# A change to a kernel

A Trainium2 kernel in Tile. Each change is traced through the code before it is run; then its result is given, and at the end why.

## The inputs

From the reference program:

~~~python
kernel_name = 'mk_adaln_attn_ffn_d2_seqx_r4_ca2e54'
~~~

The reference program's inputs, by name, type and shape:

~~~text
x: float32 [16, 256, 256]
fside_BxSxS_0: float32 [16, 256, 256]
itok_B_0_5: int32 [16]
itok_B_0_63: int32 [16]
condB_zX: float32 [16]
condB_zY: float32 [16]
condB_zR: float32 [16]
itok_B_0_15: int32 [16]
L0_cond_braak_embed: float32 [6, 256]
L0_attn_w_qkv: float32 [768, 256]
L0_attn_b_qkv: float32 [768]
L0_attn_w_out: float32 [256, 256]
L0_attn_b_out: float32 [256]
L0_cond2_W: float32 [64, 256, 256]
L0_cond2_b: float32 [64, 256]
L0_ffn_w_gate: float32 [704, 256]
L0_ffn_w_up: float32 [704, 256]
L0_ffn_w_down: float32 [256, 704]
L1_attn_g_norm: float32 [256]
L1_attn_W_qkv: float32 [256, 3072]
L1_attn_W_out: float32 [1024, 256]
L1_attn_pm: float32 [2, 16, 16, 64]
L1_cond2_fc1_w: float32 [1024, 256]
L1_cond2_fc1_b: float32 [1024]
L1_cond2_fc2_w: float32 [192, 1024]
L1_cond2_fc2_b: float32 [192]
L1_cond2_experts_w: float32 [16, 64, 1024]
L1_cond2_experts_b: float32 [16, 64]
L1_ffn_w_router: float32 [8, 256]
L1_ffn_W1: float32 [8, 1024, 256]
L1_ffn_b1: float32 [8, 1024]
L1_ffn_W2: float32 [8, 256, 1024]
L1_ffn_b2: float32 [8, 256]
L1_ffn_Ws1: float32 [1024, 256]
L1_ffn_bs1: float32 [1024]
L1_ffn_Ws2: float32 [256, 1024]
L1_ffn_bs2: float32 [256]
~~~

## The kernel

This version passes the check below. Parts that the changes do not touch are left out, as marked.

~~~python
import math
from contextlib import ExitStack
import numpy as np
import concourse.bacc as bacc
import concourse.bass as bass
import concourse.tile as tile
from concourse import mybir
from concourse.bass_utils import run_bass_kernel_spmd
from concourse.masks import make_causal_mask, make_identity
F32 = mybir.dt.float32
I32 = mybir.dt.int32
BF16 = mybir.dt.bfloat16
# ... lines 13 to 15 left out
P = 128
S = 256
D = 256
H = 16
DH0 = 16
DH1 = 64
PM = 16
FF0 = 704
FF1 = 1024
NE = 8
TOPK = 2
BLOCK = 16
NEG = -1e30
EPS = float(np.finfo(np.float32).eps)
OUT_SCALE = 1.0 / math.sqrt(1 + TOPK / NE)
TT = 256
# ... lines 32 to 35 left out
def mm(nc, out, pairs, start=True, stop=True):
    last = len(pairs) - 1
    for i, (lhsT, rhs) in enumerate(pairs):
# ... lines 39 to 44 left out
def setup(ctx, tc, a, n_batch):
    nc = tc.nc
    k = Ctx()
    k.nc, k.tc, k.a, k.B, k.turn, k.stream = nc, tc, a, n_batch, False, 0
    k.const = ctx.enter_context(tc.tile_pool(name="const", bufs=1))
# ... lines 50 to 76 stand in the diff
    k.idx = idx
    idxf = c.tile([64, 3, n_batch], F32, name="idxf")
# ... lines 79 to 83 left out
    k.n_tiles = (TOPK * n_batch * S + NE * (TT - 1)) // TT
    dram = ctx.enter_context(tc.tile_pool(name="dram", bufs=1, space=bass.MemoryType.DRAM))
# ... lines 86 to 89 left out
    k.xd = [dram.tile([S, D], F32, name=f"xd{b}") for b in range(n_batch)]
    return k
def transposed(k, dst, blocks):
    nc = k.nc
    for i in range(0, len(blocks), 4):
        group = blocks[i : i + 4]
        w = [math.prod(x.shape[1:]) for x in group]
        pt = bank(k).rearrange("p (i t) -> p i t", t=P)
# ... lines 98 to 100 left out
        while j < len(group):
            e = j
            while e < len(group) and w[e] == w[j]:
                e += 1
            copies(k)(dst[: w[j], i + j : i + e, :], pt[: w[j], j:e, :])
            j = e
class Op:
    def __init__(self, choices, outs, ins):
        self.choices, self.outs, self.ins = choices, outs, ins
COSTS = {"DVE": (0.15, 0.00105), "ACT": (0.16, 0.00083), "POOL": (0.30, 0.0016)}
HOP = 0.15
LANDING = 3.0
def is_ap(x):
# ... lines 114 to 119 stand in the diff
    def __getattr__(self, fn):
        call = getattr(self.engine, fn)
        def make(*args, **kw):
            aps = [x for x in args if is_ap(x)] + [v for n, v in kw.items() if is_ap(v) and n not in ("out", "accum_out")]
            outs = [kw[n] for n in ("out", "accum_out") if n in kw and is_ap(kw[n])]
            if "out" not in kw:
                outs.insert(0, aps.pop(0))
            return Op([(self.name, self.cost(fn, outs, aps), lambda: call(*args, **kw))], outs, aps)
        return make
    def cost(self, fn, outs, ins):
        if self.name == "SP":
# ... lines 131 to 142 stand in the diff
            each = 0.006
        return fixed + each * n + (0.3 if len(outs) > 1 else 0)
def weave(streams):
    free, written, read, rings = {}, {}, {}, {}
    names = lambda aps: [x.tensor.name for x in aps]
    def ready(op, engine):
        t = 0.0
        for n in names(op.ins):
            when, by = written.get(n, (0.0, engine))
            t = max(t, when + (HOP if by != engine else 0.0))
        for x in op.outs:
            n = x.tensor.name
            before = [written.get(n), read.get(n)]
            ring = rings.get(getattr(x.tensor, "tag", None), [])
            if n not in ring and ring:
                bufs = x.tensor.bufs or x.tensor.tag_meta.bufs
                if len(ring) >= bufs:
                    before += [written.get(ring[-bufs]), read.get(ring[-bufs])]
            for p in before:
                if p:
                    t = max(t, p[0] + (HOP if p[1] != engine else 0.0))
        return t
    def issue(op, choice, start):
        engine, cost, call = choice
        free[engine] = start + cost
        end = start + cost + (LANDING if engine == "SP" else 0.0)
        for n in names(op.ins):
            if end > read.get(n, (0.0, engine))[0]:
                read[n] = (end, engine)
        for x in op.outs:
            n, tag = x.tensor.name, getattr(x.tensor, "tag", None)
            written[n] = (end, engine)
# ... lines 175 to 204 stand in the diff
    last = len(pairs) - 1
    for i, (lhsT, rhs) in enumerate(pairs):
        yield g.pe.matmul(out, lhsT, rhs, start=start and i == 0, stop=stop and i == last)
def copy_(g, dst, src):
    a, v = g.act.copy(dst, src), g.dve.tensor_copy(dst, src)
    return Op(a.choices + v.choices, a.outs, a.ins)
def woven(k):
    nc, tc = k.nc, k.tc
    with ExitStack() as ctx:
        g = Stages()
        g.k, g.a, g.B, g.ident = k, k.a, k.B, k.ident
        g.pe, g.dve, g.act = Unit("PE", nc.tensor), Unit("DVE", nc.vector), Unit("ACT", nc.scalar)
        g.pool, g.sp = Unit("POOL", nc.gpsimd), Unit("SP", nc.sync)
        pool = lambda name, bufs, **kw: ctx.enter_context(tc.tile_pool(name=name, bufs=bufs, **kw))
        g.w = pool("w", 1)
# ... lines 220 to 229 stand in the diff
def row_of(g, src, which, b):
    i = g.k.nc.sync.value_load(g.k.idx[0:1, which, b : b + 1], min_val=0, max_val=src.shape[0] - 1)
# ... lines 232 to 239 stand in the diff
    g.wqkv, op = load(g, g.w, "wqkv0", [P, 2, 3 * D], a["w_qkv0"])
    yield op
    g.bqkv, op = load(g, g.w, "bqkv0", [P, 3 * D], a["L0_attn_b_qkv"].unsqueeze(0).to_broadcast([P, 3 * D]))
    yield op
    for name in ("cos0", "sin0", "nsin0"):
        t, op = load(g, g.w, name, [P, 2, DH0 // 2], a[name])
        setattr(g, name, t)
        yield op
    g.bout, op = load(g, g.w, "bout0", [P, D], a["L0_attn_b_out"].unsqueeze(0).to_broadcast([P, D]))
    yield op
    g.wout0, op = load(g, g.w, "wout0", [P, 2, D], a["w_out0"])
    yield op
    g.heads = []
    for name, fill in (("qpad", 0.0), ("kpad", 1.0), ("vpad", 1.0)):
        t = g.w.tile([P, 2, H, 2 * DH0], F32, name=name)
        yield g.pool.memset(t, 0.0)
        if fill:
            yield g.pool.memset(t[:, :, :, DH0 : DH0 + 1], fill)
        g.heads.append(t)
    for b in range(g.B):
        x = g.x[b]
# ... lines 261 to 269 stand in the diff
    g.x[b] = g.xp.tile([P, 2, D], F32, name="x", tag="x")
    xT = g.a_.tile([P, 2, S], F32, name="xT", tag="xT", bufs=2)
    fT = g.a_.tile([P, 2, S], F32, name="fT", tag="fT")
    f = g.a_.tile([P, 2, D], F32, name="f", tag="f")
    e = g.a_.tile([P, D], F32, name="emb", tag="emb")
    g.io[b] = xT, fT, f, e
    yield g.sp.dma_start(out=xT, in_=a["xT"][b])
    yield g.sp.dma_start(out=fT, in_=a["fT"][b])
    yield g.sp.dma_start(out=e, in_=row_of(g, a["L0_cond_braak_embed"], 0, b))
    yield g.sp.dma_start(out=f, in_=a["fside_BxSxS_0"][b].rearrange("(c p) d -> p c d", p=P))
    yield g.sp.dma_start(out=g.x[b], in_=a["x"][b].rearrange("(c p) d -> p c d", p=P))
def cross_attention(g, b):
    xT, fT, f, emb = g.io.pop(b)
    wide = lambda name: g.a_.tile([P, 2, S], F32, name=name, tag="aw", bufs=3)
    qT = wide("a_qT")
# ... lines 285 to 323 stand in the diff
        for r in range(2):
            yield g.dve.tensor_tensor(pairs(t1)[:, :, :, r], pairs(qk)[:, :, :, r], table(g.cos0), ALU.mult)
            sin = table(g.sin0 if r else g.nsin0)
            yield g.dve.tensor_tensor(pairs(t2)[:, :, :, r], pairs(qk)[:, :, :, 1 - r], sin, ALU.mult)
# ... lines 328 to 404 stand in the diff
    for st in range(2):
        yield g.pe.transpose(pt[:, st, :], oS[:, st * P : (st + 1) * P], g.ident)
    heads = pt.rearrange("p s (j d) -> p s j d", j=4)
    rinv = g.a_.tile([P, 2, 4], F32, name="b_rinv", tag="b_rinv", bufs=2)
# ... lines 409 to 414 stand in the diff
    yield from fetch_f(g, 0)
    yield from quant_weights(g)
    regions = NE * REGION * TT // (2 * g.B)
    for b in range(g.B):
        yield lambda b=b: g.done["A"] > b
        if b + 1 < g.B:
            yield from fetch_f(g, b + 1)
        yield from feed_forward0(g, b)
        for i in (2 * b, 2 * b + 1):
            rows = k.ysort[i * regions : (i + 1) * regions, :].rearrange("(p r) d -> p r d", p=P)
            yield g.sp.dma_start(out=rows, in_=k.zero.unsqueeze(1).to_broadcast([P, regions // P, D]))
        g.done["F"] = b + 1
def fetch_f(g, b):
    wc = g.f_.tile([P, 2, D], F32, name="wc", tag="wc", bufs=2)
    bc = g.f_.tile([P, D], F32, name="bc", tag="bc", bufs=2)
    which = g.k.nc.sync.value_load(g.k.idx[0:1, 1, b : b + 1], min_val=0, max_val=63)
# ... lines 431 to 438 stand in the diff
    wide = lambda t: t.unsqueeze(2).to_broadcast([rows, nb, BLOCK])
    tile_ = lambda tag: g.f_.tile([P, FF0], F32, name=tag, tag=tag)[:rows, :n]
    small = lambda tag: g.f_.tile([P, FF0 // BLOCK], F32, name=tag, tag=tag)[:rows, :nb]
    amax, unit, inv, scl = small("q_amax"), small("q_unit"), small("q_inv"), small("q_scl")
    yield g.dve.tensor_reduce(amax, blk(src), AX.X, ALU.max, apply_absolute_value=True)
# ... lines 444 to 448 left out
    yield g.act.activation(big, xn, AF.Copy, scale=MAGIC / 1.5)
# ... lines 450 to 454 left out
def transposed_f(g, dst, blocks):
# ... lines 456 to 462 stand in the diff
        full = n if w[-1] == w[0] else n - 1
# ... lines 464 to 469 stand in the diff
    g.upT = g.w.tile([P, 2, FF0], F32, name="upT")
    g.downT = g.w.tile([P, 6, D], F32, name="downT")
    for name, dst in (("L0_ffn_w_gate", g.gateT), ("L0_ffn_w_up", g.upT)):
        for r in range(0, FF0, 2 * P):
            raw = g.f_.tile([P, 2, D], F32, name="raw", tag="wide", bufs=3)
            both = FF0 - r >= 2 * P
            rows = P if both else FF0 - r - P
            for i in range(2):
                n = min(P, FF0 - r - i * P)
                yield g.sp.dma_start(out=raw[:n, i, :], in_=a[name][r + i * P : r + i * P + n, :])
            if both:
                flat = raw.rearrange("p i d -> p (i d)")
                yield from quantize(g, flat, flat, 2 * D)
# ... lines 483 to 494 stand in the diff
        yield from quantize(g, raw, raw, FF0)
        blocks = [raw[:, i : min(i + P, FF0)] for i in range(0, FF0, P)]
        yield from transposed_f(g, g.downT[:, :, r * P : (r + 1) * P], blocks)
def feed_forward0(g, b):
    x, (wc, bc) = g.x[b], g.wc.pop(b)
    wide = lambda name: g.f_.tile([P, 2, S], F32, name=name, tag="wide", bufs=3)
    quarters = [(c, st) for c in range(2) for st in range(2)]
    tok = lambda st: slice(st * P, (st + 1) * P)
# ... lines 503 to 513 stand in the diff
    yield from transposed_f(g, flat(yT), [y[:, st, c * P : (c + 1) * P] for c, st in quarters])
    half = FF0 // 2
    for st in range(2):
# ... lines 517 to 542 stand in the diff
    yield op
    g.z = []
    for n in ("condB_zX", "condB_zY", "condB_zR"):
        t, op = load(g, g.w, n, [P, g.B], a[n].unsqueeze(0).to_broadcast([P, g.B]))
        g.z.append(t)
        yield op
    g.gn, op = load(g, g.w, "g", [P, 2], a["g"])
    yield op
    g.cos1, op = load(g, g.w, "cos1", [P, S], a["cos1"])
# ... lines 552 to 561 stand in the diff
    g.keys = []
    for n in range(4):
        pmk = tile_l(g, [P, 2, 4 * PM], "pmk", 2)
        yield g.sp.dma_start(out=pmk, in_=a["pmk"][:, n])
        t = g.w.tile([P, 2, 2, PM + P], F32, name=f"keys{n}")
        for j in range(4):
            rows = row32(j, 32)
            src = pmk[rows, :, j * PM : (j + 1) * PM]
            yield g.pool.tensor_copy(t[rows, :, :, 0:PM], src.unsqueeze(2).to_broadcast([32, 2, 2, PM]))
        g.keys.append(t)
    g.mhalf = g.w.tile([P, 2], F32, name="mhalf")
    yield g.pool.memset(g.mhalf, -0.5)
# ... lines 574 to 586 stand in the diff
    yield g.pool.tensor_tensor(lx[:, :, 1 : D - 1], y[:, :, 0 : D - 2], y[:, :, 2:D], ALU.add)
# ... lines 588 to 590 left out
    yield g.dve.scalar_tensor_tensor(u, y, zr, u, ALU.mult, ALU.mult)
# ... lines 592 to 597 stand in the diff
    yield g.dve.tensor_scalar(ms, ms, 1.0 / D, EPS, ALU.mult, ALU.add)
    yield g.pool.tensor_tensor(ms, ms, g.mhalf, ALU.pow)
# ... lines 600 to 706 stand in the diff
    with ExitStack() as ctx:
        k.ps = ctx.enter_context(tc.tile_pool(name="ps", bufs=4, space=bass.MemoryType.PSUM))
        keep = ctx.enter_context(tc.tile_pool(name="moe_keep", bufs=1))
        k.xs = keep.tile([P, NT, D], F32, name="xs")
        for b in range(B):
            nc.sync.dma_start(out=k.xs[:, 2 * b : 2 * b + 2, :], in_=k.xd[b].rearrange("(s p) d -> p s d", p=P))
        k.hp = ctx.enter_context(tc.tile_pool(name="moe_h", bufs=2))
        k.p2 = ctx.enter_context(tc.tile_pool(name="moe_p2", bufs=2))
        k.yT = keep.tile([P, 2, B * S], F32, name="yT")
# ... lines 716 to 742 left out
def shared_block(k, r, w1, w2, blk):
    nc = k.nc
    gT = k.p2.tile([NE + 1, 512], F32, name="gT", tag="gT")
    pt = bank(k)
# ... lines 747 to 749 left out
    hT = k.hp.tile([P, 8, 512], F32, name="hT", tag="hT")
# ... lines 751 to 758 left out
    for t4 in range(4):
        t = 4 * blk + t4
        po = bank(k)[:, :D]
        pairs = [(hT[:, f, t4 * P : (t4 + 1) * P], w2[:, f, :]) for f in range(8)]
# ... lines 763 to 766 left out
def expert_tile(k, pool, r, t):
    nc, a = k.nc, k.a
    own = k.p2.tile([P, 10], F32, name="own_b1", tag="own_b1")
# ... lines 770 to 786 left out
    hT = k.p2.tile([P, 8, TT], F32, name="ehT", tag="ehT")
# ... lines 788 to 791 left out
    po = bank(k).rearrange("p (s d) -> p s d", s=2)
# ... lines 793 to 812 left out
def routing_state(k, keep):
    nc = k.nc
    NT = 2 * k.B
# ... lines 816 to 819 left out
    r.rank = keep.tile([P, NT, NE], F32, name="rank")
# ... lines 821 to 825 left out
    nc.gpsimd.affine_select(
        out=r.earlier,
        in_=r.earlier,
        compare_op=ALU.is_gt,
        fill=0.0,
        base=0,
        pattern=[[1, P]],
        channel_multiplier=-1,
    )
    r.all = keep.tile([P, P], BF16, name="all_ones")
    nc.gpsimd.memset(r.all, 1.0)
    r.base = keep.tile([P, NE], F32, name="region0")
# ... lines 838 to 842 left out
def route(k, r, pool, logits, t0, n):
# ... lines 844 to 846 left out
    st = pool.tile([P, n], F32, name="r_st", tag="r_st")
# ... lines 848 to 854 left out
    other, own = p.unsqueeze(2).to_broadcast(wide), p.unsqueeze(3).to_broadcast(wide)
# ... lines 856 to 877 left out
    rank = r.rank[:, t0 : t0 + n, :]
    nc.vector.tensor_copy(rank, pr)
    pos = pool.tile([P, TOPK, n], F32, name="r_pos", tag="r_pos")
    at = pool.tile([P, n, NE], F32, name="r_at", tag="r_at")
# ... lines 882 to 887 left out
    for t in range(n):
        pt = bank(k)[:, :D]
        tok = slice((t0 + t) * P, (t0 + t + 1) * P)
# ... lines 891 to 920 left out
    nc.gpsimd.iota(idx, pattern=[[1, n]], base=0, channel_multiplier=0)
# ... lines 922 to 932 left out
    nc.gpsimd.iota(ids, pattern=[[1, NE]], base=0, channel_multiplier=0)
# ... lines 934 to 962 left out
def conditioned(k, keep, r):
    nc, tc, a = k.nc, k.tc, k.a
    B, NT = k.B, 2 * k.B
    with ExitStack() as ctx:
        w = ctx.enter_context(tc.tile_pool(name="c2_w", bufs=1))
        p2 = ctx.enter_context(tc.tile_pool(name="c2_p2", bufs=2))
# ... lines 969 to 981 left out
        pb = bank(k)
        mm(nc, pb[64:128, :B], [(expb, k.onehot[0:16, 2, :])])
        nc.vector.tensor_copy(bias2[64:128, :], pb[64:128, :B])
        own = []
# ... lines 986 to 989 left out
        for blk in range(NT // 4):
# ... lines 991 to 996 left out
            xT = p2.tile([P, 2, 512], F32, name="g_xT", tag="g_xT")
# ... lines 998 to 1002 left out
            hT = k.hp.tile([P, 8, 512], F32, name="hT", tag="hT")
# ... lines 1004 to 1007 left out
            py = bank(k)
            mm(nc, py, [(fc2[:, f, :], hT[:, f, :]) for f in range(8)])
            nc.vector.tensor_scalar(k.yT[:, 0, blk * 512 : (blk + 1) * 512], py, fc2b, None, ALU.add)
            for i in range(2):
                b = 2 * blk + i
                py = bank(k)[:, :S]
# ... lines 1014 to 1016 left out
            for t4 in range(4):
                tok = slice(blk * 512 + t4 * P, blk * 512 + (t4 + 1) * P)
# ... lines 1019 to 1051 left out
def laid_out(i):
    a = {}
    same = (
        "x fside_BxSxS_0 itok_B_0_5 itok_B_0_63 itok_B_0_15 condB_zX condB_zY condB_zR L0_cond_braak_embed "
        "L0_attn_b_qkv L0_attn_b_out L0_cond2_b L0_ffn_w_gate L0_ffn_w_up L0_ffn_w_down L1_cond2_experts_b"
    )
# ... lines 1058 to 1071 left out
    pm = i["L1_attn_pm"]
    pmk = np.zeros((4, DH1 // 2, 4, 2, 4, PM), pm.dtype)
    keys = pm[0].reshape(4, 4, PM, DH1 // 2, 2)
# ... lines 1075 to 1077 left out
    pmv = np.zeros((8, PM, 2, 8, DH1), pm.dtype)
# ... lines 1079 to 1088 left out
    both = lambda e, s: np.concatenate([i[e], i[s][None]], 0)
# ... lines 1090 to 1108 left out
~~~

## The check

Each version is built for the chip and then run in the instruction-level simulator with its race detector on. The run must end, and the outputs must be finite and agree with the reference within bounds. A version can fail by a data race, a semaphore race, a deadlock, NaN or inf, wrong values, a read of memory that it has not written, or a refusal by the build. The simulator fills memory that was never written with NaN and refuses most reads of bytes that still belong to an earlier tile. Tile gives a tile its slot at its first write; tiles of one tag take their slots in the order in which the code first writes them, while other ready work may be reordered; a deadlock over slots is found when the kernel is built.

## Change 1, to the kernel above

~~~diff
--- before.py
+++ after.py
@@ -50,27 +50,8 @@
     c = k.const
     k.ident = c.tile([P, P], F32, name="ident")
     make_identity(nc, k.ident)
-    mask = c.tile([P, P], F32, name="mask")
-    make_causal_mask(nc, mask, mask_val=NEG)
-    k.identb = c.tile([P, P], BF16, name="identb")
-    k.later = c.tile([P, 2, 3, P], BF16, name="later")
-    k.later1 = c.tile([P, PM + P], BF16, name="later1")
-    nc.vector.tensor_copy(k.identb, k.ident)
-    nc.gpsimd.memset(k.later, 0.0)
-    nc.gpsimd.memset(k.later1, 0.0)
-    nc.vector.tensor_copy(k.later1[:, PM:], mask)
-    for i in (0, 2):
-        nc.vector.tensor_copy(k.later[:, 0, i, :], mask)
-        nc.gpsimd.affine_select(
-            out=k.later[:, 1, i, :],
-            in_=k.later[:, 1, i, :],
-            compare_op=ALU.is_ge,
-            fill=NEG,
-            base=0,
-            pattern=[[1, P]],
-            channel_multiplier=-1,
-        )
-    k.later = k.later.rearrange("p m i w -> p m (i w)")
+    k.mask = c.tile([P, P], F32, name="mask")
+    make_causal_mask(nc, k.mask, mask_val=NEG)
     idx = c.tile([64, 3, n_batch], I32, name="idx")
     for i, name in enumerate(("itok_B_0_5", "itok_B_0_63", "itok_B_0_15")):
         nc.sync.dma_start(out=idx[:, i, :], in_=a[name].unsqueeze(0).to_broadcast([64, n_batch]))
@@ -114,6 +95,9 @@
     return hasattr(x, "tensor") and hasattr(x, "shape")
 def row_size(ap):
     return math.prod(ap.shape[1:])
+class Want:
+    def __init__(self, free, ins):
+        self.free, self.ins = free, ins
 class Unit:
     def __init__(self, name, engine):
         self.name, self.engine = name, engine
@@ -131,12 +115,12 @@
             return 0.06
         if self.name == "PE":
             if fn == "transpose":
-                return 0.12
+                return 0.15
             lhsT, rhs = ins
             fp32 = 4 if rhs.dtype == F32 else 1
             rows, cols, n = lhsT.shape[0], row_size(lhsT), row_size(rhs)
             side = (2 if rows <= 32 else 1) * (3 if cols <= 32 else 2 if cols <= 64 else 1)
-            return max((2 if fp32 == 4 else 1) * cols / 2400, fp32 * n / 2400 / side) + 0.01
+            return max((2 if fp32 == 4 else 1) * cols / 2070, fp32 * n / 2070 / side) + 0.01
         fixed, each = COSTS[self.name]
         n = max(row_size(x) for x in outs[:1] + ins)
         if fn == "reciprocal":
@@ -175,30 +159,44 @@
             if tag is not None and n not in rings.setdefault(tag, []):
                 rings[tag].append(n)
         call()
-    waiting = [[s, None] for s in streams]
+    def least(want):
+        return min(want.free, key=lambda x: ready(Op([], [x], []), "PE"))
+    waiting = [[s, None, None] for s in streams]
     while waiting:
-        best = None
+        best, moved = None, False
         for rank, w in enumerate(waiting):
             while w[1] is None or (callable(w[1]) and w[1]()):
+                moved = True
                 try:
-                    w[1] = next(w[0])
+                    w[1], w[2] = w[0].send(w[2]), None
                 except StopIteration:
                     w[0] = None
                     break
             if w[0] is None or callable(w[1]):
                 continue
-            for c in w[1].choices:
-                start = max(ready(w[1], c[0]), free.get(c[0], 0.0))
-                key = (start + (c[1] if len(w[1].choices) > 1 else 0.0) * 0.0, rank, c[1])
+            if isinstance(w[1], Want):
+                if not w[1].free:
+                    continue
+                op = Op([("PE", 0.0, None)], [least(w[1])], w[1].ins)
+            else:
+                op = w[1]
+            for c in op.choices:
+                start = max(ready(op, c[0]), free.get(c[0], 0.0))
+                key = (start, rank, c[1])
                 if best is None or key < best[0]:
                     best = (key, w, c, start)
         waiting = [w for w in waiting if w[0] is not None]
-        if best is None:
-            assert not waiting, "all streams wait"
-            break
-        _, w, c, start = best
-        issue(w[1], c, start)
-        w[1] = None
+        if best is not None:
+            _, w, c, start = best
+            if isinstance(w[1], Want):
+                w[2] = least(w[1])
+                w[1].free.remove(w[2])
+            else:
+                issue(w[1], c, start)
+            w[1] = None
+        else:
+            assert moved, "all streams wait"
+PAIRS = 2
 class Stages:
     pass
 def mm_(g, out, pairs, start=True, stop=True):
@@ -220,10 +218,13 @@
         g.xp = pool("x", 5)
         g.a_, g.f_, g.l_ = pool("sa", 1), pool("sf", 1), pool("sl", 1)
         space = bass.MemoryType.PSUM
-        g.psa, g.psf, g.psl = pool("psa", 2, space=space), pool("psf", 1, space=space), pool("psl", 3, space=space)
-        g.x, g.io, g.done = {}, {}, {"A": 0, "F": 0, "L": 0}
+        psum = pool("psum", 1, space=space)
+        g.pairs = [psum.tile([P, 2, 512], F32, name=f"pair{i}") for i in range(PAIRS)]
+        g.singles = [psum.tile([P, 512], F32, name=f"single{i}") for i in range(8 - 2 * PAIRS)]
+        g.live, g.kT = {}, {}
+        g.x, g.io, g.done = {}, {}, {"A": 0, "M": 0, "E": 0, "F": 0, "P": 0, "G": 0, "V": 0, "L": 0}
         with tc.manual_schedule():
-            weave([stage_l(g), stage_f(g), stage_a(g)])
+            weave([stage_a(g), stage_e(g), stage_f(g), stage_p(g), stage_g(g), stage_v(g)])
 def load(g, pool, name, shape, src):
     t = pool.tile(shape, F32, name=name)
     return t, g.sp.dma_start(out=t, in_=src)
@@ -232,8 +233,10 @@
     return src[bass.ds(i, 1)].to_broadcast([P, D])
 def tile_a(g, n, name, bufs=1, tag=None):
     return g.a_.tile([P, n], F32, name=name, tag=tag or name, bufs=bufs)
-def bank2(g):
-    return g.psa.tile([P, 2, 512], F32, name="a2", tag="a2")
+def single(g, *ins):
+    return (yield Want(g.singles, ins))
+def pair(g, *ins):
+    return (yield Want(g.pairs, ins))
 def stage_a(g):
     k, a = g.k, g.a
     yield from fetch_a(g, 0)
@@ -261,9 +264,43 @@
         yield g.pool.tensor_tensor(x, x, g.bout.unsqueeze(1).to_broadcast([P, 2, D]), ALU.add)
         hT = yield from cross_attention(g, b)
         if b + 1 < g.B:
-            yield lambda b=b: b + 1 < g.done["L"] + 5
+            yield lambda: b + 1 < g.done["L"] + 5
             yield from fetch_a(g, b + 1)
-        yield from causal_attention(g, b, hT)
+        yield lambda: g.done["A"] == b
+        yield from project_heads(g, hT)
+        for n in range(4):
+            yield lambda: 4 * b + n < g.done["E"] + 2
+            g.kT[4 * b + n] = yield from heads_maximum(g, n)
+            g.done["M"] += 1
+def stage_e(g):
+    for b in range(g.B):
+        o = g.a_.tile([P, 2, D], F32, name="b_o", tag="b_o")
+        before = None
+        for n in range(5):
+            if n < 4:
+                yield lambda: g.done["M"] > 4 * b + n
+                kT, qS = g.kT.pop(4 * b + n), (yield from queries_transposed(g, n))
+                prob = [(yield from heads_exponential(g, 0, kT, qS))]
+            if n > 0:
+                yield from heads_values(g, n - 1, before, o)
+            if n < 4:
+                prob.append((yield from heads_exponential(g, 2, kT, qS)))
+                g.done["E"] += 1
+            before = prob
+        oT = g.a_.tile([P, 2, S], F32, name="b_oT", tag="b_oT")
+        both = yield from single(g, o)
+        pt = both.rearrange("p (c s) -> p c s", c=2)
+        for c in range(2):
+            for st in range(2):
+                yield g.pe.transpose(pt[:, c, st * P : (st + 1) * P], o[:, st, c * P : (c + 1) * P], g.ident)
+        yield copy_(g, oT, pt)
+        g.singles.append(both)
+        both = yield from single(g, oT)
+        pp = both.rearrange("p (s d) -> p s d", s=2)
+        for st in range(2):
+            yield from mm_(g, pp[:, st, :], [(oT[:, c, st * P : (st + 1) * P], g.wout0[:, c, :]) for c in range(2)])
+        yield g.dve.tensor_tensor(g.x[b], g.x[b], pp, ALU.add)
+        g.singles.append(both)
         g.done["A"] = b + 1
 def fetch_a(g, b):
     a = g.a
@@ -285,39 +322,46 @@
     yield g.pool.tensor_tensor(qT, xT, emb.unsqueeze(1).to_broadcast([P, 2, S]), ALU.add)
     e = wide("a_e")
     stat = tile_a(g, 4, "a_stat", 2)
-    sc = bank2(g)[:, :, :S]
+    two = yield from pair(g, qT, fT)
+    sc = two[:, :, :S]
     for st in range(2):
         yield from mm_(g, sc[:, st, :], [(qT[:, c, st * P : (st + 1) * P], fT[:, c, :]) for c in range(2)])
     yield g.dve.tensor_reduce(stat[:, 0:2], sc, AX.X, ALU.max, negate=True)
     for st in range(2):
         one = lambda i: stat[:, i + st : i + st + 1]
         yield g.act.activation(e[:, st, :], sc[:, st, :], AF.Exp, bias=one(0), accum_out=one(2))
+    g.pairs.append(two)
     yield g.dve.reciprocal(stat[:, 2:4], stat[:, 2:4])
     for st in range(2):
         yield g.dve.tensor_scalar(e[:, st, :], e[:, st, :], stat[:, 2 + st : 3 + st], None, ALU.mult)
     eT = wide("a_eT")
-    pt = bank2(g)[:, 0, :].rearrange("p (c s) -> p c s", c=2)
+    one = yield from single(g, e)
+    pt = one.rearrange("p (c s) -> p c s", c=2)
     for c in range(2):
         for st in range(2):
             yield g.pe.transpose(pt[:, c, st * P : (st + 1) * P], e[:, st, c * P : (c + 1) * P], g.ident)
     yield copy_(g, eT, pt)
-    po = bank2(g)[:, 0, :].rearrange("p (c s) -> p c s", c=2)
+    g.singles.append(one)
+    one = yield from single(g, eT)
+    po = one.rearrange("p (c s) -> p c s", c=2)
     for dc in range(2):
         yield from mm_(g, po[:, dc, :], [(f[:, c, dc * P : (dc + 1) * P], eT[:, c, :]) for c in range(2)])
     hT = wide("a_hT")
     yield copy_(g, hT, po)
+    g.singles.append(one)
     return hT
-def causal_attention(g, b, hT):
+def project_heads(g, hT):
     qp, kp, vp = g.heads
     by_head = lambda t: t.rearrange("p (h d) -> p h d", d=DH0)
     for st in range(2):
         tok = slice(st * P, (st + 1) * P)
-        pq = bank2(g)
+        pq = yield from pair(g, hT)
         yield from mm_(g, pq[:, 0, :], [(hT[:, c, tok], g.wqkv[:, c, 0 : 2 * D]) for c in range(2)])
         yield from mm_(g, pq[:, 1, :D], [(hT[:, c, tok], g.wqkv[:, c, 2 * D : 3 * D]) for c in range(2)])
         qk = tile_a(g, 2 * D, "b_qk")
         yield g.dve.tensor_tensor(qk, pq[:, 0, :], g.bqkv[:, 0 : 2 * D], ALU.add)
         yield g.dve.tensor_tensor(vp[:, st, :, 0:DH0], by_head(pq[:, 1, :D]), by_head(g.bqkv[:, 2 * D : 3 * D]), ALU.add)
+        g.pairs.append(pq)
         pairs = lambda t: t.rearrange("p (n i r) -> p n i r", i=DH0 // 2, r=2)
         table = lambda t: t[:, st, :].unsqueeze(1).to_broadcast([P, 2 * H, DH0 // 2])
         t1, t2 = tile_a(g, 2 * D, "b_t1"), tile_a(g, 2 * D, "b_t2")
@@ -328,77 +372,75 @@
         for i, dst in enumerate((qp, kp)):
             half = slice(i * D, (i + 1) * D)
             yield g.pool.tensor_tensor(dst[:, st, :, 0:DH0], by_head(t1[:, half]), by_head(t2[:, half]), ALU.add)
-    o = g.a_.tile([P, 2, D], F32, name="b_o", tag="b_o")
-    live = {}
-    for step, n in (("a", 0), ("a", 1), ("b", 0), ("a", 2), ("c", 0), ("b", 1), ("a", 3), ("c", 1), ("b", 2), ("c", 2), ("b", 3), ("c", 3)):
-        if step == "a":
-            live[n] = yield from heads_maximum(g, n)
-        elif step == "b":
-            live[n] = yield from heads_exponential(g, n, live[n])
-        else:
-            yield from heads_values(g, n, live.pop(n), o)
-    oT = g.a_.tile([P, 2, S], F32, name="b_oT", tag="b_oT")
-    pt = bank2(g)[:, 0, :].rearrange("p (c s) -> p c s", c=2)
-    for c in range(2):
-        for st in range(2):
-            yield g.pe.transpose(pt[:, c, st * P : (st + 1) * P], o[:, st, c * P : (c + 1) * P], g.ident)
-    yield copy_(g, oT, pt)
-    pp = bank2(g)[:, 0, :].rearrange("p (s d) -> p s d", s=2)
-    for st in range(2):
-        yield from mm_(g, pp[:, st, :], [(oT[:, c, st * P : (st + 1) * P], g.wout0[:, c, :]) for c in range(2)])
-    yield g.dve.tensor_tensor(g.x[b], g.x[b], pp, ALU.add)
 def row32(j, n):
     return slice(32 * j, 32 * j + n)
 def heads_maximum(g, n):
     qp, kp, _ = g.heads
     t = g.a_.tile([P, 2, S], F32, name="b_qkT", tag="b_qkT", bufs=2)
-    pt = bank2(g)[:, 0, :].rearrange("p (i s) -> p i s", i=2)
+    one = yield from single(g, qp, kp)
+    pt = one.rearrange("p (i s) -> p i s", i=2)
     for i, src in enumerate((qp, kp)):
         for st in range(2):
             yield g.pe.transpose(pt[:, i, st * P : (st + 1) * P], src[:, st, 4 * n : 4 * n + 4, :], g.ident)
     yield copy_(g, t, pt)
+    g.singles.append(one)
     qT, kT = t[:, 0, :], t[:, 1, :]
     for j0 in (0, 2):
-        sc = bank2(g)[:, :, : 3 * P]
-        for i in range(2):
-            yield g.pe.matmul(sc[:, i, :], g.k.identb, g.k.later[:, 0, :], start=True, stop=False)
+        two = yield from pair(g, t)
+        sc = two[:, :, : 3 * P]
         for st in range(2):
             for i in range(2):
                 rows = row32(j0 + i, DH0)
                 out = sc[:, i, st * P : (2 * st + 1) * P]
-                yield g.pe.matmul(out, qT[rows, st * P : (st + 1) * P], kT[rows, 0 : (st + 1) * P], start=False, stop=st == 1)
+                yield g.pe.matmul(out, qT[rows, st * P : (st + 1) * P], kT[rows, 0 : (st + 1) * P], start=True, stop=True)
+        own = sc.rearrange("p i (m w) -> p i m w", m=3)[:, :, 0:3:2, :]
+        mask = g.k.mask.unsqueeze(1).unsqueeze(1).to_broadcast([P, 2, 2, P])
+        yield g.dve.tensor_tensor(own, own, mask, ALU.add)
         for st in range(2):
             shift = qp[:, st, 4 * n + j0 : 4 * n + j0 + 2, DH0]
             yield g.dve.tensor_reduce(shift, sc[:, :, st * P : (2 * st + 1) * P], AX.X, ALU.max, negate=True)
+        g.pairs.append(two)
     return kT
-def heads_exponential(g, n, kT):
+def queries_transposed(g, n):
     qp = g.heads[0]
     qS = g.a_.tile([P, S], F32, name="b_qS", tag="b_qS", bufs=2)
-    pt = bank2(g)[:, 0, :S]
+    one = yield from single(g, qp)
+    pt = one[:, :S]
     for st in range(2):
         yield g.pe.transpose(pt[:, st * P : (st + 1) * P], qp[:, st, 4 * n : 4 * n + 4, :], g.ident)
     yield copy_(g, qS, pt)
-    prob = []
-    for j0 in (0, 2):
-        sc = bank2(g)[:, :, : 3 * P]
+    g.singles.append(one)
+    return qS
+def heads_exponential(g, j0, kT, qS):
+    two = yield from pair(g, qS, kT)
+    sc = two[:, :, : 3 * P]
+    for kb in range(2):
         for i in range(2):
-            yield g.pe.matmul(sc[:, i, :], g.k.identb, g.k.later[:, 1, :], start=True, stop=False)
-        for kb in range(2):
-            for i in range(2):
-                rows = row32(j0 + i, DH0 + 1)
-                out = sc[:, i, 2 * kb * P : (2 + kb) * P]
-                yield g.pe.matmul(out, kT[rows, kb * P : (kb + 1) * P], qS[rows, kb * P :], start=False, stop=kb == 1)
-        e = g.a_.tile([P, 2, 3 * P], F32, name="b_e", tag="b_e", bufs=3)
-        yield g.act.activation(e, sc, AF.Exp, scale=DH0**-0.5)
-        prob.append(e)
-    return prob
+            rows = row32(j0 + i, DH0 + 1)
+            out = sc[:, i, 0:P] if kb else sc[:, i, P:]
+            yield g.pe.matmul(out, kT[rows, kb * P : (kb + 1) * P], qS[rows, kb * P :], start=True, stop=True)
+    e = g.a_.tile([P, 3, 2, P], F32, name="b_e", tag="b_e", bufs=3)
+    by_head = e.rearrange("p m i w -> p i m w")
+    yield g.act.activation(by_head, sc.rearrange("p i (m w) -> p i m w", m=3), AF.Exp, scale=DH0**-0.5)
+    g.pairs.append(two)
+    own = e[:, 0:2].rearrange("p m i w -> p (m i) w")
+    yield g.pool.affine_select(
+        out=own,
+        in_=own,
+        compare_op=ALU.is_ge,
+        fill=0.0,
+        base=0,
+        pattern=[[0, 4], [1, P]],
+        channel_multiplier=-1,
+    )
+    return e
 def heads_values(g, n, prob, o):
     vp = g.heads[2]
-    both = bank2(g)
-    po, pt = both[:, 0, :S], both[:, 1, :S].rearrange("p (s t) -> p s t", s=2)
+    both = yield from single(g, *prob, vp)
+    po, pt = both[:, :S], both[:, S:].rearrange("p (s t) -> p s t", s=2)
     for kb in range(2):
         for j in range(4):
-            e = prob[j // 2][:, j % 2, 2 * kb * P : (2 + kb) * P]
+            e = prob[j // 2][:, 0, j % 2, :] if kb else prob[j // 2][:, 1:3, j % 2, :]
             yield g.pe.matmul(po[row32(j, 32), kb * P :], vp[:, kb, 4 * n + j, :], e, start=kb == 0, stop=kb == 1)
     oS = g.a_.tile([P, S], F32, name="b_oS", tag="b_oS", bufs=2)
     yield copy_(g, oS, po)
@@ -409,6 +451,7 @@
     yield g.dve.reciprocal(rinv, heads[:, :, :, DH0])
     dst = o[:, :, 4 * DH0 * n : 4 * DH0 * (n + 1)].rearrange("p s (j d) -> p s j d", j=4)
     yield g.dve.tensor_tensor(dst, heads[:, :, :, 0:DH0], rinv.unsqueeze(3).to_broadcast([P, 2, 4, DH0]), ALU.mult)
+    g.singles.append(both)
 def stage_f(g):
     k, a = g.k, g.a
     g.wc = {}
@@ -431,8 +474,6 @@
     yield g.sp.dma_start(out=wc, in_=g.a["cat_w"][bass.ds(which, 1)].rearrange("e p c h -> p (e c) h"))
     yield g.sp.dma_start(out=bc, in_=row_of(g, g.a["L0_cond2_b"], 1, b))
     g.wc[b] = wc, bc
-def bank1(g):
-    return g.psf.tile([P, 512], F32, name="f1", tag="f1")
 def quantize(g, src, dst, n, rows=P):
     nb = n // BLOCK
     blk = lambda t: t.rearrange("p (b i) -> p b i", i=BLOCK)
@@ -456,7 +497,8 @@
     for i in range(0, len(blocks), 4):
         group = blocks[i : i + 4]
         w = [x.shape[1] for x in group]
-        pt = bank1(g).rearrange("p (i t) -> p i t", t=P)
+        one = yield from single(g, *group)
+        pt = one.rearrange("p (i t) -> p i t", t=P)
         for j, x in enumerate(group):
             yield g.pe.transpose(pt[: w[j], j, :], x, g.ident)
         n = len(group)
@@ -464,6 +506,7 @@
         yield copy_(g, dst[: w[0], i : i + full, :], pt[: w[0], :full, :])
         if full < n:
             yield copy_(g, dst[: w[-1], i + full : i + n, :], pt[: w[-1], full:n, :])
+        g.singles.append(one)
 def quant_weights(g):
     a = g.a
     g.gateT = g.w.tile([P, 2, FF0], F32, name="gateT")
@@ -483,12 +526,14 @@
             else:
                 yield from quantize(g, raw[:, 0, :], raw[:, 0, :], D)
                 yield from quantize(g, raw[:rows, 1, :], raw[:rows, 1, :], D, rows)
-            pt = bank1(g).rearrange("p (c i t) -> p c i t", c=2, t=P)
+            one = yield from single(g, raw)
+            pt = one.rearrange("p (c i t) -> p c i t", c=2, t=P)
             for i in range(2):
                 n = min(P, FF0 - r - i * P)
                 for c in range(2):
                     yield g.pe.transpose(pt[:, c, i, :n], raw[:n, i, c * P : (c + 1) * P], g.ident[:n, :n])
                 yield copy_(g, dst[:, :, r + i * P : r + i * P + n], pt[:, :, i, :n])
+            g.singles.append(one)
     for r in range(2):
         raw = g.f_.tile([P, FF0], F32, name="raw", tag="d_h")
         yield g.sp.dma_start(out=raw, in_=a["L0_ffn_w_down"][r * P : (r + 1) * P, :])
@@ -503,11 +548,13 @@
     xT = wide("c_xT")
     flat = lambda t: t.rearrange("p c (s t) -> p (c s) t", t=P)
     yield from transposed_f(g, flat(xT), [x[:, st, c * P : (c + 1) * P] for c, st in quarters])
-    py = bank1(g).rearrange("p (s d) -> p s d", s=2)
+    one = yield from single(g, xT, wc)
+    py = one.rearrange("p (s d) -> p s d", s=2)
     for st in range(2):
         yield from mm_(g, py[:, st, :], [(xT[:, c, tok(st)], wc[:, c, :]) for c in range(2)])
     y = wide("c_y")
     yield g.dve.tensor_tensor(y, py, bc.unsqueeze(1).to_broadcast([P, 2, D]), ALU.add)
+    g.singles.append(one)
     yf = y.rearrange("p s d -> p (s d)")
     yield from quantize(g, yf, yf, 2 * D)
     yT = wide("c_yT")
@@ -517,26 +564,30 @@
         h = g.f_.tile([P, FF0], F32, name="d_h", tag="d_h")
         for i in range(2):
             cols = slice(i * half, (i + 1) * half)
-            pg = bank1(g)[:, :half]
+            one = yield from single(g, yT)
+            pg = one[:, :half]
             yield from mm_(g, pg, [(yT[:, c, tok(st)], g.gateT[:, c, cols]) for c in range(2)])
             th = g.f_.tile([P, half], F32, name="d_th", tag="d_th")
             yield g.act.activation(th, pg, AF.Tanh, scale=0.5)
             yield g.dve.scalar_tensor_tensor(th, th, 1.0, pg, ALU.add, ALU.mult)
-            pu = bank1(g)[:, :half]
+            g.singles.append(one)
+            one = yield from single(g, yT)
+            pu = one[:, :half]
             yield from mm_(g, pu, [(yT[:, c, tok(st)], g.upT[:, c, cols]) for c in range(2)])
             yield g.dve.scalar_tensor_tensor(h[:, cols], th, 0.5, pu, ALU.mult, ALU.mult)
+            g.singles.append(one)
         yield from quantize(g, h, h, FF0)
         hT = g.f_.tile([P, 6, P], F32, name="d_hT", tag="d_hT")
         yield from transposed_f(g, hT, [h[:, i : min(i + P, FF0)] for i in range(0, FF0, P)])
-        pd = bank1(g)[:, :D]
+        one = yield from single(g, hT)
+        pd = one[:, :D]
         rows = [min(P, FF0 - i * P) for i in range(6)]
         yield from mm_(g, pd, [(hT[: rows[i], i, :], g.downT[: rows[i], i, :]) for i in range(6)])
         yield g.dve.tensor_tensor(x[:, st, :], x[:, st, :], pd, ALU.add)
-def bank3(g):
-    return g.psl.tile([P, 512], F32, name="l1", tag="l1")
+        g.singles.append(one)
 def tile_l(g, shape, name, bufs=1, tag=None):
     return g.l_.tile(shape, F32, name=name, tag=tag or name, bufs=bufs)
-def stage_l(g):
+def stage_p(g):
     k, a = g.k, g.a
     yield lambda: g.done["A"] > 0
     g.lap, op = load(g, g.w, "lap", [P, 2, S], a["lap"])
@@ -552,10 +603,24 @@
     yield op
     g.sin1, op = load(g, g.w, "sin1", [P, S], a["sin1"])
     yield op
-    g.pmv = g.w.tile([64, 4, 4 * DH1], F32, name="pmv")
-    for n in range(4):
-        rows, cols = slice(64 * (n % 2), 64 * (n % 2) + 64), slice(256 * (n % 2), 256 * (n % 2) + 256)
-        yield g.sp.dma_start(out=g.pmv[:, n, :], in_=a["pmv"][rows, n // 2, cols])
+    g.pmo = g.w.tile([P, 2, D], F32, name="pmo")
+    pmv = tile_l(g, [P, 2, 2, 2 * P], "wq", 2)
+    yield g.sp.dma_start(out=pmv, in_=a["pmv"].rearrange("p c (r w) -> p c r w", r=2))
+    for c in range(2):
+        wo = tile_l(g, [P, 4, D], "wq", 2)
+        yield g.sp.dma_start(out=wo, in_=a["w_out1"][:, 4 * c : 4 * c + 4, :])
+        pmvT = tile_l(g, [P, 4, P], "f_pT", 3)
+        one = yield from single(g, pmv)
+        pt = one.rearrange("p (i t) -> p i t", i=4)
+        for i in range(4):
+            yield g.pe.transpose(pt[:, i, :], pmv[:, c, i // 2, (i % 2) * P : (i % 2 + 1) * P], g.ident)
+        yield copy_(g, pmvT, pt)
+        g.singles.append(one)
+        one = yield from single(g, pmvT, wo)
+        pm = one[:, :D]
+        yield from mm_(g, pm, [(pmvT[:, i, :], wo[:, i, :]) for i in range(4)])
+        yield copy_(g, g.pmo[:, c, :], pm)
+        g.singles.append(one)
     g.cosq, g.sinq = g.w.tile([P, S], F32, name="cosq"), g.w.tile([P, S], F32, name="sinq")
     yield g.pool.tensor_scalar(g.cosq, g.cos1, DH1**-0.5, None, ALU.mult)
     yield g.pool.tensor_scalar(g.sinq, g.sin1, DH1**-0.5, None, ALU.mult)
@@ -574,13 +639,15 @@
     for b in range(g.B):
         yield lambda b=b: g.done["F"] > b
         zT = yield from diffuse(g, b)
-        yield from segment_attention(g, b, zT)
-        yield g.sp.dma_start(out=k.xd[b].rearrange("(s p) d -> p s d", p=P), in_=g.x.pop(b))
-        g.done["L"] = b + 1
+        for n in range(4):
+            yield lambda i=4 * b + n: i < g.done["V"] + 3
+            g.live[4 * b + n] = yield from project4(g, n, zT)
+            g.done["P"] += 1
 def diffuse(g, b):
     zx, zy, zr = (z[:, b : b + 1] for z in g.z)
     y = g.x[b]
-    ply = bank3(g).rearrange("p (s d) -> p s d", s=2)
+    one = yield from single(g, y)
+    ply = one.rearrange("p (s d) -> p s d", s=2)
     for st in range(2):
         yield from mm_(g, ply[:, st, :], [(g.lap[:, c, st * P : (st + 1) * P], y[:, c, :]) for c in range(2)])
     lx, u = tile_l(g, [P, 2, D], "e_lx"), tile_l(g, [P, 2, D], "e_u")
@@ -592,6 +659,7 @@
     yield g.dve.scalar_tensor_tensor(lx, y, -2.0, lx, ALU.mult, ALU.add)
     yield g.dve.scalar_tensor_tensor(u, lx, zx, u, ALU.mult, ALU.add)
     yield g.dve.scalar_tensor_tensor(u, ply, zy, u, ALU.mult, ALU.add)
+    g.singles.append(one)
     ms = tile_l(g, [P, 2], "e_ms", 2)
     for st in range(2):
         yield g.act.activation(lx[:, st, :], u[:, st, :], AF.Square, accum_out=ms[:, st : st + 1])
@@ -600,107 +668,131 @@
     for st in range(2):
         yield g.dve.tensor_scalar(u[:, st, :], u[:, st, :], ms[:, st : st + 1], None, ALU.mult)
     zT = tile_l(g, [P, 2, S], "e_zT")
-    pt = bank3(g).rearrange("p (c t) -> p c t", c=2)
+    one = yield from single(g, u)
+    pt = one.rearrange("p (c t) -> p c t", c=2)
     for c in range(2):
         for st in range(2):
             yield g.pe.transpose(pt[:, c, st * P : (st + 1) * P], u[:, st, c * P : (c + 1) * P], g.ident)
     for c in range(2):
         yield g.act.activation(zT[:, c, :], pt[:, c, :], AF.Copy, scale=g.gn[:, c : c + 1])
+    g.singles.append(one)
     return zT
-def segment_attention(g, b, zT):
-    live = {}
-    for step, n in (("p", 0), ("s", 0), ("p", 1), ("t", 0), ("s", 1), ("p", 2), ("t", 1), ("s", 2), ("p", 3), ("t", 2), ("s", 3), ("t", 3)):
-        if step == "p":
-            live[n] = yield from project4(g, n, zT)
-        elif step == "s":
-            q, v, wo = live[n]
-            prob, pm = yield from scores4(g, n, q)
-            live[n] = prob, pm, v, wo
-        else:
-            yield from values4(g, n, b, *live.pop(n))
 def project4(g, n, zT):
     a = g.a
     wq = tile_l(g, [P, 2, 2, 2 * P], "wq", 2)
     for which in range(2):
         cols = slice((8 * which + 2 * n) * P, (8 * which + 2 * n + 2) * P)
         yield g.sp.dma_start(out=wq[:, which], in_=a["w_qk1"][:, :, cols])
-    wv, wo = tile_l(g, [P, 2, 4 * DH1], "wv", 2), tile_l(g, [P, 2, D], "wo", 2)
+    wv, wo = tile_l(g, [P, 2, 4 * DH1], "wv", 2), tile_l(g, [P, 2, D], "wo", 3)
     yield g.sp.dma_start(out=wv, in_=a["w_v1"][:, :, n * 4 * DH1 : (n + 1) * 4 * DH1])
     yield g.sp.dma_start(out=wo, in_=a["w_out1"][:, 2 * n : 2 * n + 2, :])
-    q = tile_l(g, [P, 2, S], "f_q", 2)
+    q = tile_l(g, [P, 2, S], "f_q", 3)
     by_seg = lambda t: t.rearrange("p (s t) -> p s t", s=2)
     for which in range(2):
-        pq = bank3(g).rearrange("p (r t) -> p r t", r=2)
+        one = yield from single(g, wq, zT)
+        pq = one.rearrange("p (r t) -> p r t", r=2)
         for r in range(2):
             yield from mm_(g, pq[:, r, :], [(wq[:, which, c, r * P : (r + 1) * P], zT[:, c, :]) for c in range(2)])
         t1, t2 = tile_l(g, [P, 2, S], "f_t1"), tile_l(g, [P, 2, S], "f_t2")
         cos, sin = (g.cos1, g.sin1) if which else (g.cosq, g.sinq)
         yield g.dve.tensor_tensor(t1, pq, cos.unsqueeze(1).to_broadcast([P, 2, S]), ALU.mult)
         yield g.dve.tensor_tensor(t2, pq, sin.unsqueeze(1).to_broadcast([P, 2, S]), ALU.mult)
+        g.singles.append(one)
         dst = [g.keys[n][:, r, :, PM:] if which else by_seg(q[:, r, :]) for r in range(2)]
         yield g.pool.tensor_tensor(dst[0], by_seg(t1[:, 0, :]), by_seg(t2[:, 1, :]), ALU.subtract)
         yield g.pool.tensor_tensor(dst[1], by_seg(t1[:, 1, :]), by_seg(t2[:, 0, :]), ALU.add)
-    v = tile_l(g, [P, 2, 4 * DH1], "f_v", 2)
-    pv = bank3(g).rearrange("p (s d) -> p s d", s=2)
+    v = tile_l(g, [P, 2, 4 * DH1], "f_v", 3)
+    one = yield from single(g, wv, zT)
+    pv = one.rearrange("p (s d) -> p s d", s=2)
     for st in range(2):
         yield from mm_(g, pv[:, st, :], [(zT[:, c, st * P : (st + 1) * P], wv[:, c, :]) for c in range(2)])
     yield copy_(g, v, pv)
+    g.singles.append(one)
     return q, v, wo
-def scores4(g, n, q):
+def stage_g(g):
+    for i in range(4 * g.B):
+        yield lambda: g.done["P"] > i and g.done["V"] > i - 2
+        g.live[i] = yield from scores4(g, i % 4, *g.live[i])
+        g.done["G"] = i + 1
+def stage_v(g):
+    for i in range(4 * g.B):
+        yield lambda: g.done["G"] > i
+        b, n = divmod(i, 4)
+        yield from values4(g, n, b, *g.live.pop(i))
+        g.done["V"] = i + 1
+        if n == 3:
+            yield g.sp.dma_start(out=g.k.xd[b].rearrange("(s p) d -> p s d", p=P), in_=g.x.pop(b))
+            g.done["L"] = b + 1
+def scores4(g, n, q, v, wo):
     keys = g.keys[n]
     prob = tile_l(g, [P, 2, 4, PM + P], "f_prob", 2)
-    pm = tile_l(g, [P, 2, 4, PM], "f_pm", 2)
+    if n % 2 == 0:
+        g.pm = tile_l(g, [P, 2, 8, PM], "f_pm", 2)
+    pm = g.pm[:, :, 4 * (n % 2) : 4 * (n % 2) + 4, :]
     stat = tile_l(g, [P, 3, 2, 4], "f_stat", 2)
     mx, sums, rinv = (stat[:, i] for i in range(3))
     for j0 in (0, 2):
-        sc = [bank3(g)[:, : 2 * (PM + P)].rearrange("p (s w) -> p s w", s=2) for _ in range(2)]
-        for i in range(2):
-            mask = g.k.later1.unsqueeze(1).to_broadcast([P, 2, PM + P])
-            yield g.pe.matmul(sc[i], g.k.identb, mask, start=True, stop=False)
+        two = yield from pair(g, q, keys)
+        sc = [two[:, i, : 2 * (PM + P)].rearrange("p (s w) -> p s w", s=2) for i in range(2)]
         for st in range(2):
             for r in range(2):
                 for i in range(2):
                     rows = row32(j0 + i, 32)
                     lhsT, rhs = q[rows, r, st * P : (st + 1) * P], keys[rows, r, st, :]
-                    yield g.pe.matmul(sc[i][:, st, :], lhsT, rhs, start=False, stop=st == 1 and r == 1)
+                    yield g.pe.matmul(sc[i][:, st, :], lhsT, rhs, start=r == 0, stop=r == 1)
         for i in range(2):
             j = j0 + i
+            own = sc[i][:, :, PM:]
+            yield g.dve.tensor_tensor(own, own, g.k.mask.unsqueeze(1).to_broadcast([P, 2, P]), ALU.add)
             yield g.dve.tensor_reduce(mx[:, :, j], sc[i], AX.X, ALU.max, negate=True)
             for st in range(2):
                 one = lambda t: t[:, st, j : j + 1]
                 yield g.act.activation(prob[:, st, j, :], sc[i][:, st, :], AF.Exp, bias=one(mx), accum_out=one(sums))
+        g.pairs.append(two)
     yield g.dve.reciprocal(rinv, sums)
     for dst, src in ((pm, prob[:, :, :, 0:PM]), (prob[:, :, :, PM:], prob[:, :, :, PM:])):
         yield g.pool.tensor_tensor(dst, src, rinv.unsqueeze(3).to_broadcast(list(src.shape)), ALU.mult)
-    return prob, pm
+    return prob, g.pm, v, wo
 def values4(g, n, b, prob, pm, v, wo):
-    ppT = g.l_.tile([64, S], F32, name="f_ppT", tag="f_ppT", bufs=2)
-    pt = bank3(g)[:64, :S]
-    for st in range(2):
-        yield g.pe.transpose(pt[:, st * P : (st + 1) * P], pm[:, st].rearrange("p j n -> p (j n)"), g.ident)
-    yield copy_(g, ppT, pt)
     pT = []
     for st in range(2):
         t = tile_l(g, [P, 4, P], "f_pT", 3)
-        pb = bank3(g).rearrange("p (j t) -> p j t", j=4)
+        one = yield from single(g, prob)
+        pb = one.rearrange("p (j t) -> p j t", j=4)
         for j in range(4):
             yield g.pe.transpose(pb[:, j, :], prob[:, st, j, PM:], g.ident)
         yield copy_(g, t, pb)
+        g.singles.append(one)
         pT.append(t)
-    po = bank3(g).rearrange("p (c t) -> p c t", c=2)
+    one = yield from single(g, v, *pT)
+    po = one.rearrange("p (c t) -> p c t", c=2)
     for c in range(2):
-        yield g.pe.matmul(po[:, c, :], g.pmv[:, n, 2 * c * DH1 : (2 * c + 2) * DH1], ppT, start=True, stop=False)
         for st in range(2):
             for i in range(2):
                 out = po[i * DH1 : (i + 1) * DH1, c, st * P : (st + 1) * P]
                 h = 2 * c + i
-                yield g.pe.matmul(out, v[:, st, h * DH1 : (h + 1) * DH1], pT[st][:, h, :], start=False, stop=st == 1)
+                yield g.pe.matmul(out, v[:, st, h * DH1 : (h + 1) * DH1], pT[st][:, h, :], start=True, stop=True)
     oT = tile_l(g, [P, 2, S], "f_oT", 2)
     yield copy_(g, oT, po)
-    pp = bank3(g).rearrange("p (s d) -> p s d", s=2)
-    for st in range(2):
-        yield from mm_(g, pp[:, st, :], [(oT[:, c, st * P : (st + 1) * P], wo[:, c, :]) for c in range(2)])
+    g.singles.append(one)
+    if n % 2 == 1:
+        ppT = tile_l(g, [P, S], "f_ppT")
+        one = yield from single(g, pm)
+        pt = one[:, :S]
+        for st in range(2):
+            yield g.pe.transpose(pt[:, st * P : (st + 1) * P], pm[:, st].rearrange("p j n -> p (j n)"), g.ident)
+        yield copy_(g, ppT, pt)
+        g.singles.append(one)
+    one = yield from single(g, oT)
+    pp = one.rearrange("p (s d) -> p s d", s=2)
+    for st in range(2):
+        tok = slice(st * P, (st + 1) * P)
+        pairs = [(oT[:, c, tok], wo[:, c, :]) for c in range(2)]
+        if n % 2 == 1:
+            pairs.append((ppT[:, tok], g.pmo[:, n // 2, :]))
+        yield from mm_(g, pp[:, st, :], pairs)
     yield g.dve.tensor_tensor(g.x[b], g.x[b], pp, ALU.add)
+    g.singles.append(one)
 def mixture(k, out):
     nc, tc, a = k.nc, k.tc, k.a
     B, NT = k.B, 2 * k.B
~~~

### Trace

1. Hunks in order.
   - setup drops `identb`, `later` and `later1`, and keeps `k.mask`, F32 [128,128].
   - A `Want` class appears; cost constants change; `weave` uses `send` and hands out PSUM tiles.
   - PSUM pools psa/psf/psl become `g.pairs` (2 tiles of 2 banks) and `g.singles` (4 of one bank).
   - Six streams replace three, gated by counters M, E, P, G, V.
   - `heads_maximum` and `scores4` add the mask on DVE in PSUM. `heads_exponential` reorders its blocks and masks on Pool with `affine_select`; `heads_values` reads that layout.
   - `stage_p` builds `g.pmo` through tags "wq" and "f_pT".
   - `wo`, `f_q`, `f_v` go to 3 slots; `f_pm` holds 8 heads; `values4` adds the pm part on odd n only.

2. PSUM total: 2·2 + 4 = 8 banks, against 2·2 + 1 + 3 = 8 before. Each tile has its own name, as `keys{n}` has in a one-slot pool, so all stay resident. Every `append` follows the yield of the last reader, so that reader is traced before the next owner's matmul. Both touch one tile, and Tile adds the WAR wait.

3. Can `weave` stall falsely? A first `send` carries None, since `w[2]` starts as None. A `Want` with an empty list is skipped. If stream 0 is skipped and stream 3 then appends in the same pass, `moved` is true and the loop runs again. No stream asks for a second PSUM tile while holding one: `values4`, `transposed_f` and `feed_forward0` all append before the next request. No circular hold exists.

4. Counters. For b=0: `heads_maximum` n=0,1 pass `4*b + n < E + 2` with E=0; n=2 needs E=1, set after unit 0's second exponential. Tag b_qkT has 2 slots, so unit 2 takes the slot of finished unit 0. With b=1, `done["A"] == b` holds `project_heads` until stage_e has finished batch 0, so qpad, kpad and vpad are free. `b_e` has 3: two of `before` plus the new first one make three, and the second comes after `heads_values` has read `before`. Within budget.

5. Segment counters. P runs unit i when `i < V + 3`, so unit i-3 is finished and the three slots of `wo`, `f_q`, `f_v` suffice. G needs V ≥ i-1, so unit i-2 has released `f_prob`. `g.pm` allocated at even i serves i and i+1; the third, at i+4, needs V ≥ i+3, past the reader at i+1. `keys[n]` is rewritten at i+4 when V ≥ i+2, after unit i's scores. All consistent.

6. Does tag "wq" with two slots deadlock in the pmo prelude? First writes run pmv, wo(c=0), pmvT transposes, matmuls, then wo(c=1). pmv is still read after wo(c=1)'s DMA, by the c=1 transposes. A strict rotation would make wo(c=1) wait on pmv and stall. Tile, however, takes a slot from the free pool, and wo(c=0) had its last reader in the c=0 `mm_`, traced before. The free slot is wo(c=0)'s, so the DMA waits only for those matmuls. Each tile is 4 KiB. The next `wq` comes after the c=1 matmuls.

7. pmo arithmetic. The pmv partitions are (8 heads, 16) per group c, with 512 columns. Chunk i holds heads 2i, 2i+1; `w_out1` chunk 4c+i holds heads 8c+2i, 8c+2i+1, matching the old use of chunk 2n+c. pmo[:, c] is pmv times w_out. On odd n, `pm` as (8·16) gives ppT rows in that head order: even n fills 0:4, odd n 4:8. Adding once per pair is the same sum.

8. `heads_maximum`: the st=0 columns 0:128 and st=1 columns 128:384 fill all 384. `0:3:2` picks blocks 0 and 2, the two diagonals, as the old `later[:, 0]` did. Each output gets a single matmul with `start=True`. The Trainium skill on PSUM says the flag clears bits over the bank, not data, so st=0 survives. The DVE add has one PSUM input and a 4-byte output.

9. `scores4`: in bank i the order is st0 r0 (start), st0 r1, st1 r0 (start), st1 r1. The second start clears bits only after st0's sum is complete. Row tiles j0 and j0+1 go to different banks of the pair, so the row-tile bank rule is kept; DVE and ACT reads separate the j0 trips. `values4` now has one matmul per output block, so `start=True` loses nothing.

10. `heads_exponential`: block 0 is kb1/q1, block 1 is kb0/q0, block 2 is kb0/q1. Diagonals are blocks 0 and 1, which `e[:, 0:2]` covers as 4 runs of 128. The condition is w - p ≥ 0, query at or after key, fill 0.0. `heads_values` takes `1:3` for kb=0 (256 columns) and 0 for kb=1. Could exp of an unmasked future score become inf? Overflow needs an excess near 350 before the 0.25 scale; the lines show nothing so large.

11. Legality. The `affine_select` operand is SBUF, so Pool may touch it. The moving operand `e[:, 1:3, j % 2, :]` is [128,2,128] against a 256-column output; element counts agree at 256. `po` and `pt` now share a bank. The transposes need oS, whose copy read po, so nothing overlaps.

12. SBUF growth: wo, f_q and f_v add 2 KiB each, f_pm 1 KiB. pmv gives back 2 KiB net, ppT 1 KiB, and the constants about 2 KiB: net near 2 KiB. The full total cannot be formed.

13. Old names: no printed reader of `identb`, `later`, `later1`, `bank1`, `bank2` or `bank3` remains; lines left out cannot be checked.

14. No fault is established. The riskiest new access is the wo(c=1) DMA on tag "wq" while pmv lives; the c=0 `mm_` ahead of it frees the other slot. Next is the 3-D moving operand in `heads_values`. The forecast is a pass.

Verdict before the run: it passes the check (chance of passing: 79 in 100).

### Result

The version passed the check. It also gave the right result on a Trainium2 chip.

## Why change 1 passed

A near version deadlocked:

~~~text
DeadlockException: Deadlock detected!
Tile raw_725 (needed by I-726, InstDMACopy from kernel.py::111) is waiting for a slot of tag 'd_h' of pool 'sf' (bufs=1); all of that tag's slots are held by raw_633.
Tile b_e_572 (needed by I-573, InstActivation from kernel.py::111) is waiting for a slot of tag 'b_e' (without tag= or offset=, a tile's tag is its name) of pool 'sa' (bufs=3); all of that tag's slots are held by b_e_476, b_e_491, b_e_555.
If the tiles on a line above must be live at the same time, raise bufs= for their tag or give some of them another tag.
  line 1194, in kernel: with tile.TileContext(nc) as tc:
~~~

From that version to this one (the hunks that bear on the fault; 3 others are left out):

~~~diff
--- before.py
+++ after.py
@@ -280,8 +280,11 @@
             if n < 4:
                 yield lambda: g.done["M"] > 4 * b + n
-                prob = yield from heads_exponential(g, n, g.kT.pop(4 * b + n))
-                g.done["E"] += 1
+                kT, qS = g.kT.pop(4 * b + n), (yield from queries_transposed(g, n))
+                prob = [(yield from heads_exponential(g, 0, kT, qS))]
             if n > 0:
                 yield from heads_values(g, n - 1, before, o)
+            if n < 4:
+                prob.append((yield from heads_exponential(g, 2, kT, qS)))
+                g.done["E"] += 1
             before = prob
         oT = g.a_.tile([P, 2, S], F32, name="b_oT", tag="b_oT")
@@ -399,5 +402,5 @@
         g.pairs.append(two)
     return kT
-def heads_exponential(g, n, kT):
+def queries_transposed(g, n):
     qp = g.heads[0]
     qS = g.a_.tile([P, S], F32, name="b_qS", tag="b_qS", bufs=2)
@@ -408,28 +411,28 @@
     yield copy_(g, qS, pt)
     g.singles.append(one)
-    prob = []
-    for j0 in (0, 2):
-        two = yield from pair(g, qS, kT)
-        sc = two[:, :, : 3 * P]
-        for kb in range(2):
-            for i in range(2):
-                rows = row32(j0 + i, DH0 + 1)
-                out = sc[:, i, 2 * kb * P : (2 + kb) * P]
-                yield g.pe.matmul(out, kT[rows, kb * P : (kb + 1) * P], qS[rows, kb * P :], start=True, stop=True)
-        e = g.a_.tile([P, 2, 3 * P], F32, name="b_e", tag="b_e", bufs=3)
-        yield g.act.activation(e, sc, AF.Exp, scale=DH0**-0.5)
-        g.pairs.append(two)
-        own = e.rearrange("p i (m w) -> p i m w", m=3)[:, :, 0:3:2, :]
-        yield g.pool.affine_select(
-            out=own,
-            in_=own,
-            compare_op=ALU.is_ge,
-            fill=0.0,
-            base=0,
-            pattern=[[0, 2], [0, 2], [1, P]],
-            channel_multiplier=-1,
-        )
-        prob.append(e)
-    return prob
+    return qS
+def heads_exponential(g, j0, kT, qS):
+    two = yield from pair(g, qS, kT)
+    sc = two[:, :, : 3 * P]
+    for kb in range(2):
+        for i in range(2):
+            rows = row32(j0 + i, DH0 + 1)
+            out = sc[:, i, 0:P] if kb else sc[:, i, P:]
+            yield g.pe.matmul(out, kT[rows, kb * P : (kb + 1) * P], qS[rows, kb * P :], start=True, stop=True)
+    e = g.a_.tile([P, 3, 2, P], F32, name="b_e", tag="b_e", bufs=3)
+    by_head = e.rearrange("p m i w -> p i m w")
+    yield g.act.activation(by_head, sc.rearrange("p i (m w) -> p i m w", m=3), AF.Exp, scale=DH0**-0.5)
+    g.pairs.append(two)
+    own = e[:, 0:2].rearrange("p m i w -> p (m i) w")
+    yield g.pool.affine_select(
+        out=own,
+        in_=own,
+        compare_op=ALU.is_ge,
+        fill=0.0,
+        base=0,
+        pattern=[[0, 4], [1, P]],
+        channel_multiplier=-1,
+    )
+    return e
 def heads_values(g, n, prob, o):
     vp = g.heads[2]
~~~

The easiest place to break was tag `b_e`, with `bufs=3`. `stage_e` runs `heads_values(g, n - 1, before, o)` one unit late, so both tiles of unit n-1 stay live into unit n.

In the near version `heads_exponential` filled both tiles of unit n (`prob.append(e)` for each j0) before `heads_values` read `before`. That makes 2 + 2 = 4 live tiles for three slots. The message names three holders, b_e_476, b_e_491 and b_e_555, and b_e_572 waiting at I-573, an activation. Likely these are unit 0's pair, unit 1's first tile and unit 1's second. The slot could be freed only by matmuls that the code writes after that activation.

This version fills only `prob = [(yield from heads_exponential(g, 0, kT, qS))]`, then runs `heads_values`, and only then `prob.append((yield from heads_exponential(g, 2, kT, qS)))`. The peak is 2 + 1 = 3, and the second exponential reuses a slot that the values matmuls release.

The `d_h` line of the message is likely a consequence: work on raw_633 stuck behind the blocked activation. No printed hunk between the two versions touches that tag's lines.

The rule comes from the message and the stated check: first writes of a tag follow code order, and a slot must be released before it is reused. The new column order of `b_e` is matched by `heads_values`; its effect alone is not run.

The trace in hindsight. Step 4 decided it: it counted "two of `before` plus the new first one make three" and put the second exponential after the read of `before`, exactly the order that the near version lacked. Step 14 ranked the "wq" DMA as riskiest, while the near run broke on `b_e`, already closed in step 4. The pass settles the doubts left over from step 6 (slots of "wq"), step 11 (the 3-D moving operand), step 12 (space: 6 + 1 - 2 - 1 - 2, about 2 KiB net) and step 13 (old names). Step 7 leaned partly on the left-out body of `laid_out` for the content of pmv, and step 10 on scores staying moderate.

To carry over. Under `tc.manual_schedule()`, when a pipelined loop consumes the previous unit's tiles late, count the tiles of the tag live at each first write, in code order, against `bufs`, and check that the releasing reader is written before the write that needs the slot.
